# A change to a kernel

A Trainium2 kernel in raw Bass. Each change is traced through the code before it is run; then its result is given, and at the end why.

## The reference

~~~python
import numpy as np
import jax
import jax.numpy as jnp
def _softmax(x, axis=-1):
    return jax.nn.softmax(x, axis=axis)
def _gelu(x):
    return jax.nn.gelu(x, approximate=True)
def _silu(x):
    return jax.nn.silu(x)
def _sigmoid(x):
    return jax.nn.sigmoid(x)
def _layernorm(x, axis=-1, eps=1e-05):
    m = jnp.mean(x, axis=axis, keepdims=True)
    v = jnp.var(x, axis=axis, keepdims=True)
    return (x - m) / jnp.sqrt(v + eps)
def _scatter_add(tgt, idx, src, axis=0):
    return tgt.at[idx].add(src)
def _segment_sum(src, seg, n):
    return jax.ops.segment_sum(src, seg, n)
kernel_name = 'mk_seq_postln_d1_jaxref_r8_39c0b5'
def setup_inputs(seed: int=0):
    np.random.seed(seed)
    _w = jnp.asarray
    def _L0_attn_setup():
        import jax, jax.numpy as jnp
        import numpy as np
        from math import sqrt
        N_HEAD = 16
        W_SCALE = 0.02
        def _reference_tuple_inner(x, W_dq, W_uq, W_dkv, W_uk, W_uv, W_o):
            B, T, C = x.shape
            nh = N_HEAD
            hs = C // nh
            n_kvl = W_dkv.shape[0]
            k_eff = (W_dq.T @ W_uq.T @ W_uk).reshape(nh, hs, n_kvl)
            v_eff = jnp.transpose((W_uv.T @ W_o.T).reshape(n_kvl, nh, hs), (1, 0, 2))
            c_kv = x @ W_dkv.T
            q = x @ W_dq.T @ W_uq.T
            q = q.reshape(B, T, nh, hs)
            q_lat = jnp.einsum('bqhd,hdl->bhql', q, k_eff)
            attn = jnp.einsum('bhql,bkl->bhqk', q_lat, c_kv) / sqrt(hs)
            causal = jnp.tril(jnp.ones((T, T), dtype=bool))
            attn = jnp.where(causal[None, None], attn, -jnp.inf)
            attn = jax.nn.softmax(attn, axis=-1)
            y_lat = jnp.einsum('bhqk,bkl->bhql', attn, c_kv)
            y = jnp.einsum('bhql,hld->bqhd', y_lat, v_eff).reshape(B, T, C)
            return (y, c_kv)
        key = jax.random.key(seed)
        ks = jax.random.split(key, 7)
        B, T, C = (2, 256, 128)
        QL, KVL = (64, 64)
        return {'x': jax.random.normal(ks[0], (B, T, C), dtype=jnp.float32), 'W_dq': jax.random.normal(ks[1], (QL, C), dtype=jnp.float32) * W_SCALE, 'W_uq': jax.random.normal(ks[2], (C, QL), dtype=jnp.float32) * W_SCALE, 'W_dkv': jax.random.normal(ks[3], (KVL, C), dtype=jnp.float32) * W_SCALE, 'W_uk': jax.random.normal(ks[4], (C, KVL), dtype=jnp.float32) * W_SCALE, 'W_uv': jax.random.normal(ks[5], (C, KVL), dtype=jnp.float32) * W_SCALE, 'W_o': jax.random.normal(ks[6], (C, C), dtype=jnp.float32) * W_SCALE}
    _L0_attn_in = _L0_attn_setup()
    def _L0_ffn_setup():
        import jax, jax.numpy as jnp
        import numpy as np
        NUM_GROUPS = 2
        EXPERT_CAPACITY = 80
        NUM_SELECTED = 2
        key = jax.random.key(seed)
        k1, k2, k3, k4 = jax.random.split(key, 4)
        B, S, H, E, F = (4, 256, 128, 8, 512)
        return {'input_emb': jax.random.normal(k1, (B, S, H), dtype=jnp.float32), 'w_router': jax.random.normal(k2, (H, E), dtype=jnp.float32) * 0.02, 'wi': jax.random.normal(k3, (E, H, F), dtype=jnp.float32) * 0.02, 'wo': jax.random.normal(k4, (E, F, H), dtype=jnp.float32) * 0.02}
    _L0_ffn_in = _L0_ffn_setup()
    _d = {'L0_attn_x': _L0_attn_in['x'], 'L0_attn_W_dq': _L0_attn_in['W_dq'], 'L0_attn_W_uq': _L0_attn_in['W_uq'], 'L0_attn_W_dkv': _L0_attn_in['W_dkv'], 'L0_attn_W_uk': _L0_attn_in['W_uk'], 'L0_attn_W_uv': _L0_attn_in['W_uv'], 'L0_attn_W_o': _L0_attn_in['W_o'], 'L0_ffn_w_router': _L0_ffn_in['w_router'], 'L0_ffn_wi': _L0_ffn_in['wi'], 'L0_ffn_wo': _L0_ffn_in['wo']}
    _x0 = _d['L0_attn_x']
    _d['L0_attn_x'] = jax.random.normal(jax.random.fold_in(jax.random.key(seed), 1), (1, 2048, 128), dtype=_x0.dtype)
    del _x0
    return _d
def reference(L0_attn_x, L0_attn_W_dq, L0_attn_W_uq, L0_attn_W_dkv, L0_attn_W_uk, L0_attn_W_uv, L0_attn_W_o, L0_ffn_w_router, L0_ffn_wi, L0_ffn_wo):
    def _L0_attn_ref(x, W_dq, W_uq, W_dkv, W_uk, W_uv, W_o):
        import jax, jax.numpy as jnp
        import numpy as np
        from math import sqrt
        N_HEAD = 16
        W_SCALE = 0.02
        def _reference_tuple_inner(x, W_dq, W_uq, W_dkv, W_uk, W_uv, W_o):
            B, T, C = x.shape
            nh = N_HEAD
            hs = C // nh
            n_kvl = W_dkv.shape[0]
            k_eff = (W_dq.T @ W_uq.T @ W_uk).reshape(nh, hs, n_kvl)
            v_eff = jnp.transpose((W_uv.T @ W_o.T).reshape(n_kvl, nh, hs), (1, 0, 2))
            c_kv = x @ W_dkv.T
            q = x @ W_dq.T @ W_uq.T
            q = q.reshape(B, T, nh, hs)
            q_lat = jnp.einsum('bqhd,hdl->bhql', q, k_eff)
            attn = jnp.einsum('bhql,bkl->bhqk', q_lat, c_kv) / sqrt(hs)
            causal = jnp.tril(jnp.ones((T, T), dtype=bool))
            attn = jnp.where(causal[None, None], attn, -jnp.inf)
            attn = jax.nn.softmax(attn, axis=-1)
            y_lat = jnp.einsum('bhqk,bkl->bhql', attn, c_kv)
            y = jnp.einsum('bhql,hld->bqhd', y_lat, v_eff).reshape(B, T, C)
            return (y, c_kv)
        return _reference_tuple_inner(x, W_dq, W_uq, W_dkv, W_uk, W_uv, W_o)[0]
    def _L0_ffn_ref(input_emb, w_router, wi, wo):
        import jax, jax.numpy as jnp
        import numpy as np
        NUM_GROUPS = 2
        EXPERT_CAPACITY = 80
        NUM_SELECTED = 2
        B, S, H = input_emb.shape
        E = w_router.shape[1]
        G = NUM_GROUPS
        T = B * S // G
        C = EXPERT_CAPACITY
        K = NUM_SELECTED
        x = input_emb.reshape(G, T, H)
        router_logits = jnp.einsum('gth,he->gte', x.astype(jnp.float32), w_router.astype(jnp.float32))
        router_probs = jax.nn.softmax(router_logits, axis=-1)
        gate, idx = jax.lax.top_k(router_probs, K)
        mask = jax.nn.one_hot(idx, E, dtype=jnp.float32)
        mask_kt = jnp.swapaxes(mask, 1, 2).reshape(G, K * T, E)
        pos = jnp.cumsum(mask_kt, axis=1) * mask_kt - 1.0
        pos = jnp.swapaxes(pos.reshape(G, K, T, E), 1, 2)
        disp_k = jax.nn.one_hot(pos, C, dtype=jnp.float32) * mask[..., None]
        dispatch = disp_k.sum(axis=2)
        combine = jnp.einsum('gtk,gtkec->gtec', gate, disp_k)
        expert_in = jnp.einsum('gtec,gth->egch', dispatch, x)
        h = jax.nn.relu(jnp.einsum('egch,ehf->egcf', expert_in, wi))
        expert_out = jnp.einsum('egcf,efh->egch', h, wo)
        y = jnp.einsum('gtec,egch->gth', combine, expert_out)
        return y.reshape(B, S, H)
    x = L0_attn_x
    x = _layernorm(x + _L0_attn_ref(x, L0_attn_W_dq, L0_attn_W_uq, L0_attn_W_dkv, L0_attn_W_uk, L0_attn_W_uv, L0_attn_W_o), axis=-1)
    x = _layernorm(x + _L0_ffn_ref(x, L0_ffn_w_router, L0_ffn_wi, L0_ffn_wo), axis=-1)
    return x
_drawn_inputs = setup_inputs
def setup_inputs(seed=0):
    import zlib
    import numpy as np
    out = dict(_drawn_inputs(seed))
    spreads = {}
    factors = {'L0_attn_W_dq': 8.0,
     'L0_attn_W_uq': 8.0,
     'L0_attn_W_dkv': 8.0,
     'L0_attn_W_uk': 8.0,
     'L0_attn_W_uv': 8.0,
     'L0_attn_W_o': 8.0,
     'L0_ffn_w_router': 6.068,
     'L0_ffn_wi': 6.957,
     'L0_ffn_wo': 5.789}
    for name, (base, spread) in spreads.items():
        noise = np.random.default_rng([zlib.crc32(name.encode()), seed]).standard_normal(out[name].shape)
        drawn = base * np.exp(spread * noise) if base else spread * noise
        out[name] = jnp.asarray(drawn.astype(out[name].dtype))
    for name, factor in factors.items():
        out[name] = (out[name] * factor).astype(out[name].dtype)
    return out
~~~

## The kernel

This version passes the check below. Parts that the changes do not touch are left out, as marked.

~~~python
from contextlib import ExitStack
import numpy as np
import concourse.bass as bass
from concourse import mybir
P = 128
T, C = 2048, 128
HEADS, HD = 16, 8
LAT = 64
QUERIES = 512
SUPERS = T // QUERIES
TILES = T // P
QT = QUERIES // P
HG = 4
GROUPS = HEADS // HG
UNITS = SUPERS * GROUPS
PARTS = 3
COPIES = (PARTS + 2, PARTS)
SPLITS = 3
STORES = (2, 1)
MROW = 126
VC = HD + 1
PRING = 12
SRING = 3
AHEAD = 1
EARLY = 16
LEAD = 5
ITEM_WORK = 2400
RUSH, RUSH_WORK = 20, 3000
LAG = 2
BIG = -1e38
EXPERTS, FF, CAP = 8, 512, 80
MOE_GROUPS = 2
MT = TILES // MOE_GROUPS
SLOTS = EXPERTS * CAP
ZERO_ROW = SLOTS
TRASH = SLOTS + 1
IN_ROWS = TRASH + 2 * MT * P
FC = FF // P
ST = SLOTS // P
PIECE = 2
PIECES = MT // PIECE
BLENDED = 2
BT = BLENDED * PIECE
EPS = 1e-5
F32, BF16, U32 = mybir.dt.float32, mybir.dt.bfloat16, mybir.dt.uint32
ALU = mybir.AluOpType
ACT = mybir.ActivationFunctionType
AX = mybir.AxisListType
def super_of(u):
    return u // GROUPS
def unit_steps(u):
    return QT * (super_of(u) + 1)
STEPS = [(u, j) for u in range(UNITS) for j in range(unit_steps(u))]
FIRST = [sum(unit_steps(v) for v in range(u)) for u in range(UNITS + 1)]
NSTEP = len(STEPS)
def first_query(u, j):
    return P * max(0, j - QT * super_of(u))
def is_diagonal(u, j):
    return j >= QT * super_of(u)
def max_items(u):
    return [(qt, h, c) for qt in range(QT) for h in range(HG) for c in range(super_of(u) + 1)]
ITEMS_BEFORE = [0]
for _u in range(UNITS):
    ITEMS_BEFORE.append(ITEMS_BEFORE[-1] + len(max_items(_u)))
def max_step(u):
    return max(0, FIRST[u] - LEAD - 1)
def item_work(i):
    u, qt, _, c = ALL_ITEMS[i]
    return 60 + (QUERIES if c < super_of(u) else (qt + 1) * P)
def woven():
    per_step = [[] for _ in STEPS]
    i, b, work = len(ALL_ITEMS) - 1, FIRST[UNITS - 1], 0
    while i >= ITEMS_BEFORE[AHEAD] + EARLY:
        last = max_step(ALL_ITEMS[i][0])
        limit = ITEM_WORK if b >= RUSH else RUSH_WORK
# ... lines 76 to 81 left out
        i -= 1
    return [[row[len(row) * gap // 4:len(row) * (gap + 1) // 4] for gap in range(4)] for row in per_step]
ALL_ITEMS = [(u, *it) for u in range(UNITS) for it in max_items(u)]
WOVEN = woven()
for _u in range(AHEAD + 2, UNITS):
    assert ITEMS_BEFORE[_u] not in sum(sum(WOVEN[:max_step(_u - 2) + 2], []), [])
WIDE = max_step(UNITS - 1) + 2
def score_bank(n):
    return n % SRING if n < HG * WIDE else n % (2 * SRING)
def used_before(n):
    return max((m for m in range(max(0, n - 4 * SRING), n) if score_bank(m) == score_bank(n)), default=None)
def schedule():
    out = []
    for u in range(AHEAD, UNITS):
        out.append((max_step(u), "max_rows", u))
        out.append((max_step(u) + 1, "max_turn", u))
    for u in range(UNITS):
        out.append((FIRST[u + 1] - 1 + LAG, "keep_y", u))
    for s in range(SUPERS):
        b = FIRST[GROUPS * (s + 1)] + 3
        for q in range(QT):
            out.append((b + q, "y_turn", QT * s + q))
        out += [(b + 4, "norm_ln", ("attn", s)), (b + 5, "norm_out", ("attn", s)), (b + 6, "x1_turn", s), (b + 7, "logits", s)]
    for g in range(MOE_GROUPS):
        b = FIRST[2 * GROUPS * (g + 1)] + 3 + 8
        out += [(b, "top2", g), (b + 1, "count", g), (b + 1, "slots", g)]
        b += 9 if g < MOE_GROUPS - 1 else 2
        if g < MOE_GROUPS - 1:
            out += [(b, "in_turn", (g, 0)), (b + 1, "in_turn", (g, 1))]
            b += 1
        else:
            out += [(b, "one_hot", g), (b, "dispatch", (g, 0)), (b, "dispatch", (g, 1)), (b, "gated", g)]
        out.append((b + 1, "expert_h", (g, 0)))
        for e in range(EXPERTS):
            if e + 1 < EXPERTS:
                out.append((b + 3 + 2 * e, "expert_h", (g, e + 1)))
            out.append((b + 2 + 2 * e + (g == MOE_GROUPS - 1), "expert_o", (g, e)))
        b += 2 * EXPERTS + 2
        out.append((b, "send_back", g))
        if g == MOE_GROUPS - 1:
            out += [(b, "gated_turn", e) for e in range(EXPERTS)]
            out += [(b, "blend", PIECES * g + piece) for piece in range(BLENDED)]
        b = FIRST[UNITS - 1] + 1 if g < MOE_GROUPS - 1 else b + 1
        for piece in range(PIECES):
            k = PIECES * g + piece
            out += [(b, "combine", k), (b + 1, "norm_ln", ("moe", k)), (b + 2, "norm_out", ("moe", k))]
            b += 3
    return sorted(out, key=lambda x: x[0])
SCHEDULE = schedule()
LAST = max(x[0] for x in SCHEDULE)
TASKS = [[x[1:] for x in SCHEDULE if x[0] == b] for b in range(LAST + 1)]
ORDERED = [x for b in TASKS for x in b]
ITEMS_AFTER = [ITEMS_BEFORE[AHEAD] + EARLY + sum(len(gap) for row in WOVEN[:b + 1] for gap in row) for b in range(NSTEP)]
FILLED = ("max_rows", "y_turn", "norm_out", "logits", "top2", "combine")
CONSUMER = {"max_turn": "scalar", "y_turn": "vector", "x1_turn": "scalar", "logits": "vector", "count": "vector",
            "in_turn": "scalar", "dispatch": "scalar", "gated_turn": "scalar", "blend": "vector", "expert_h": "scalar", "expert_o": "vector"}
TURNS = [x for x in ORDERED if x[0] in CONSUMER]
TURN = {x: n for n, x in enumerate(TURNS)}
TAIL_TURN = sum(1 for b in TASKS[:NSTEP + LAG] for x in b if x[0] in CONSUMER)
TAIL_BANKS = (7, 0, 1, 2, 3, 4, 5)
def bank_of(n):
    return 7 if n < TAIL_TURN else TAIL_BANKS[(n - TAIL_TURN) % len(TAIL_BANKS)]
def emptied(n):
    return sum(1 for m in range(n + 1) if CONSUMER[TURNS[m][0]] == CONSUMER[TURNS[n][0]])
def inputs_from(g, e):
    name = "in_turn" if g < MOE_GROUPS - 1 else "dispatch"
    return TURN[(name, (g, ((e + 1) * CAP - 1) // QUERIES))]
def norm_count(key):
    return [x[1] for x in ORDERED if x[0] == "norm_ln"].index(key) + 1
def program(nc, x_d, wdq_d, wuq_d, wdkv_d, wuk_d, wuv_d, wo_d, router_d, wi_d, wo2_d, out_d):
    ctx = ExitStack()
    with ctx:
        def sb(name, shape, dt=F32):
            return ctx.enter_context(nc.sbuf_tensor(name, shape, dt))
        def sem(name):
            return ctx.enter_context(nc.semaphore(name))
        parts_d = [nc.dram_tensor(f"parts_{n}", (COPIES[i], C, T), BF16, kind="Internal").ap() for i, n in enumerate("kq")]
        exp_in_d = nc.dram_tensor("exp_in", (IN_ROWS, C), F32, kind="Internal").ap()
        exp_out_d = [nc.dram_tensor(f"exp_out_{g}", (SLOTS + 1, C), F32, kind="Internal").ap() for g in range(MOE_GROUPS)]
# ... lines 161 to 163 left out
        probs = sb("probs", [P, PRING, QUERIES])
        x = sb("x", [P, TILES, C])
        x1 = sb("x1", [P, TILES, C])
        yT = [sb(f"yT{g}", [P, QUERIES]) for g in range(GROUPS)]
        wi = sb("wi", [P, EXPERTS, FF])
        wo2 = sb("wo2", [P, EXPERTS, FC, C])
# ... lines 170 to 176 left out
        after = kT[:, :, :].rearrange("p h t -> p (h t)")
# ... lines 178 to 182 left out
        blended_from = gated_from + 2 * EXPERTS * BT * P
        gatedT = after[:, gated_from:blended_from].bitcast(F32).rearrange("p (e t) -> p e t", e=EXPERTS)
        blended = after[:, blended_from:blended_from + 2 * BT * C].bitcast(F32).rearrange("p (n c) -> p n c", c=C)
        router = sb("router", [C, EXPERTS])
        small = wo2[:, :, :, :].rearrange("p e f c -> p (e f c)")[:, T:2 * T]
        def early(i, rows, cols):
            return small[0:rows, i * C:i * C + cols]
        wdq, wuq, wdkv, wuk = early(0, LAT, C), early(1, C, LAT), early(2, LAT, C), early(3, C, LAT)
        wuv, wo, wuqT, woT = early(4, C, LAT), early(5, C, C), early(6, LAT, C), early(7, C, C)
        uq_uk, keffT, veff = early(8, LAT, LAT), early(9, LAT, C), early(10, LAT, C)
        qw, kw, vw = early(11, C, C), early(12, C, C), early(13, C, C)
        ident = sb("ident", [P, P])
        ident16 = sb("ident16", [P, P], BF16)
        ones16 = sb("ones16", [P, P], BF16)
        tri16 = sb("tri16", [P, P], BF16)
        later16 = sb("later16", [P, P], BF16)
        causal = sb("causal", [P, QUERIES])
        iota_e = sb("iota_e", [P, EXPERTS])
        trash1 = sb("trash1", [P, 2 * MT])
        unused = [sb(f"unused{i}", [P, QUERIES], BF16) for i in range(2)]
        part_max = [sb(f"part_max{i}", [P, QT * HG, SUPERS]) for i in range(2)]
        neg_max = sb("neg_max", [P, QT * HG])
        max16 = [sb(f"max16_{i}", [P, QT, 2, HG], BF16) for i in range(2)]
        maxT = [sb(f"maxT{i}", [2 * HG, QUERIES], BF16) for i in range(2)]
        recip = sb("recip", [P, HEADS, 1])
        res = sb("res", [P, QT, C])
        stats = sb("stats", [P, QT, 6])
        mv = sb("mv", [P, QT, 2])
        var = sb("var", [P, QT])
        lnv = sb("lnv", [P, QT])
        rs0 = sb("rs0", [P, QT])
# ... lines 214 to 237 left out
        ring = ctx.enter_context(nc.psum_tensor("ring", [P, 2 * SRING, QUERIES], F32))
        scT = [ring[:, i, :] for i in range(SRING)]
        sc = [ring[:, SRING + i, :] for i in range(SRING)]
        acc = ctx.enter_context(nc.psum_tensor("acc", [P, QUERIES], F32))
        ms = ctx.enter_context(nc.psum_tensor("ms", [P, QUERIES], F32))
        BANKS = [*scT, *sc, acc[:, :], ms[:, :]]
        s_w = sem("s_w")
        s_router = sem("s_router")
        s_x = [sem(f"s_x{i}") for i in range(SUPERS)]
        s_ffw = sem("s_ffw")
        s_const = sem("s_const")
        s_const_v = sem("s_const_v")
        s_rows = sem("s_rows")
# ... lines 251 to 258 left out
        kq_r1 = sem("kq_r1")
        kq_mid = sem("kq_mid")
        kq_lo = sem("kq_lo")
        parts_out = [sem(f"parts_out{i}") for i in range(2 * SPLITS)]
        v_made = sem("v_made")
        v_kept = sem("v_kept")
        kq_first = [sem(f"kq_first{g}") for g in range(GROUPS)]
        kq_in = [sem(f"kq_in{i}") for i in range(SUPERS)]
        sc_made = sem("sc_made")
        sc_used = sem("sc_used")
        max_done = sem("max_done")
        maxT_kept = sem("maxT_kept")
        max_in = [sem(f"max_in{i}") for i in range(2)]
        scT_made = sem("scT_made")
        exp_done = sem("exp_done")
        pv_done = sem("pv_done")
        y_kept = sem("y_kept")
        turn_made = sem("turn_made")
        empty = {"vector": sem("empty_v"), "scalar": sem("empty_s")}
        attn_kept = sem("attn_kept")
        summed = sem("summed")
        var_ready = sem("var_ready")
        rs_ready = sem("rs_ready")
        x1_done = sem("x1_done")
        lgm_done = sem("lgm_done")
        ex_done = sem("ex_done")
        mask_done = sem("mask_done")
        slots_done = sem("slots_done")
        cleared = sem("cleared")
        scattered = sem("scattered")
        numbered = sem("numbered")
# ... lines 290 to 293 left out
        o_out = sem("o_out")
        gathered = [sem(f"gathered{k}") for k in range(PIECES * MOE_GROUPS)]
        out_ready = sem("out_ready")
        s_out = sem("s_out")
        chain = sem("chain")
        def turn_bank(task):
            return BANKS[bank_of(TURN[task])]
        def take_bank(eng, task):
            n = TURN[task]
            before = [m for m in range(n) if bank_of(m) == bank_of(n)]
            if before:
                eng.wait_ge(empty[CONSUMER[TURNS[before[-1]][0]]], emptied(before[-1]))
        def kq_banks(i):
            return (sc[0], sc[1]) if i % 2 == 0 else (acc, ms)
        def moe_rows(k):
            piece = k - PIECES * (MOE_GROUPS - 1)
            if 0 <= piece < BLENDED:
                return blended[:, piece * PIECE:(piece + 1) * PIECE, :]
            return x[:, k * PIECE:(k + 1) * PIECE, :]
        def token_rows(d, a, b):
            return d[a * P:b * P, :].rearrange("(n p) c -> p n c", p=P)
        block = ctx.enter_context(nc.Block())
        @block.sync
        def _(sp):
            for dst, src in ((wuq, wuq_d), (wuk, wuk_d), (wo, wo_d), (wdq, wdq_d), (wuv, wuv_d), (wdkv, wdkv_d)):
                sp.dma_start(dst, src).then_inc(s_w, 16)
            def clear_slots():
                sp.wait_ge(s_const, 3)
                sp.dma_start(exp_in_d[0:SLOTS, :].rearrange("(n p) c -> p n c", p=P),
                             causal[:, 0:C].unsqueeze(1).to_broadcast([P, ST, C])).then_inc(cleared, 16)
                for g in range(MOE_GROUPS):
                    sp.dma_start(exp_out_d[g][ZERO_ROW:ZERO_ROW + 1, :], causal[0:1, 0:C]).then_inc(cleared, 16)
            def store_parts(i, n):
                sp.wait_ge(kq_mid, 2 * i + n + 1)
                sp.wait_ge(kq_lo, 2 * i + n + 1)
                for first in range(0, COPIES[n], PARTS):
                    count = min(PARTS, COPIES[n] - first)
                    sp.dma_start(parts_d[n].rearrange("b c t -> c b t")[:, first:first + count, i * QUERIES:(i + 1) * QUERIES],
                                 split[2 * (i % SPLITS) + n][:, 0:count, :]).then_inc(parts_out[2 * (i % SPLITS) + n], 16)
            def load_products(n, a, b, done, heads=(0, HEADS)):
                lo, hi = heads
                rows = PARTS * HD
                all_rows = parts_d[n].rearrange("b (d h) t -> (b d) h t", h=HEADS)
                dst = kT[:, :, a * QUERIES:b * QUERIES] if n == 0 else qT[a % 2][:, :, :]
                for turn in range(PARTS):
                    first = turn * HD if n == 0 else 0
                    sp.dma_start(dst[turn * rows:(turn + 1) * rows, lo:hi, :],
                                 all_rows[first:first + rows, lo:hi, a * QUERIES:b * QUERIES]).then_inc(done, 16)
# ... lines 342 to 354 left out
            for n in range(2):
                sp.wait_ge(*((s_rows, 2) if n == 0 else (q_rows, 1)))
                sp.wait_ge(parts_out[2 + n], 16 * STORES[n])
                load_products(n, 1, 2, kq_in[1])
            sp.wait_ge(s_rows, SUPERS)
            for i in range(2, SUPERS):
                for n in range(2):
# ... lines 362 to 366 left out
            for b in range(LAST + 1):
                if b == FIRST[GROUPS]:
                    for i in range(SUPERS):
                        sp.wait_ge(parts_out[2 * (i % SPLITS) + 1], 16 * STORES[1] * (i // SPLITS + 1))
                    sp.wait_ge(v_made, SUPERS)
                    sp.dma_start(wi[:, :, :], wi_d.rearrange("e h f -> h e f")).then_inc(s_ffw, 16)
                    sp.dma_start(wo2[:, :, :, :], wo2_d.rearrange("e (f p) h -> p e f h", p=P)).then_inc(s_ffw, 16)
                for name, arg in TASKS[b]:
                    if name == "max_turn" and arg in (GROUPS + 1, 2 * GROUPS + 1):
                        s = super_of(arg) + 1
                        sp.wait_ge(scT_made, HG * FIRST[GROUPS * (s - 1)])
                        load_products(1, s, s + 1, kq_in[s])
                    if name == "expert_o" and arg[1] in (EXPERTS // 2 - 1, EXPERTS - 1):
                        g, e = arg
                        e0 = e + 1 - EXPERTS // 2
                        sp.wait_ge(o_kept, EXPERTS * g + e + 1)
                        sp.dma_start(exp_out_d[g][e0 * CAP:(e + 1) * CAP, :].rearrange("(e p) h -> p e h", p=CAP),
                                     x[0:CAP, g * MT + e0:g * MT + e + 1, :]).then_inc(o_out, 16)
                    if name == "slots" and arg < MOE_GROUPS - 1:
                        sp.wait_ge(scattered, 16 * 2 * MT)
                        sp.dma_start(ein, exp_in_d[0:SLOTS, :].rearrange("(n p) c -> p n c", p=P)).then_inc(ein_in, 16)
                    if name == "norm_out" and arg[0] == "moe":
                        k = arg[1]
                        sp.wait_ge(out_ready, k + 1)
                        sp.dma_start(token_rows(out_d, k * PIECE, (k + 1) * PIECE),
                                     moe_rows(k)).then_inc(s_out, 16)
            sp.wait_ge(s_out, 16 * PIECES * MOE_GROUPS)
        @block.gpsimd
        def _(pool):
            nc.gpsimd.memset(ident[:, :], 0.0).then_inc(s_const, 1)
            nc.gpsimd.memset(ones16[:, :], 1.0).then_inc(s_const, 1)
            nc.gpsimd.memset(causal[:, :], 0.0).then_inc(s_const, 1)
            pool.wait_ge(s_const, 3)
            nc.gpsimd.affine_select(out=ident[:, :], in_=ident[:, :], compare_op=ALU.not_equal, fill=1.0, base=0,
                                    pattern=[[-1, P]], channel_multiplier=1).then_inc(s_const, 1)
            pool.wait_ge(s_const, 4)
            nc.gpsimd.tensor_copy(ident16[:, :], ident[:, :]).then_inc(s_const, 1)
            nc.gpsimd.affine_select(out=tri16[:, :], in_=ones16[:, :], compare_op=ALU.is_ge, fill=0.0, base=0,
                                    pattern=[[1, P]], channel_multiplier=-1).then_inc(s_const, 1)
            nc.gpsimd.memset(later16[:, :], 0.0).then_inc(s_const, 1)
            pool.wait_ge(s_const, 7)
            nc.gpsimd.affine_select(out=later16[:, :], in_=later16[:, :], compare_op=ALU.is_ge, fill=BIG, base=0,
                                    pattern=[[1, P]], channel_multiplier=-1).then_inc(s_const, 1)
            tri = causal[:, QUERIES - P:QUERIES]
            nc.gpsimd.affine_select(out=tri, in_=tri, compare_op=ALU.is_ge, fill=BIG, base=0,
                                    pattern=[[-1, P]], channel_multiplier=1).then_inc(s_const, 1)
            one_pair = 0x3F803F80
            def fill_k(i):
                rows = kT[P // 2:P, :, i * QUERIES:(i + 1) * QUERIES].bitcast(U32)
                nc.gpsimd.memset(rows, one_pair).then_inc(s_rows, 1)
            pool.wait_ge(s_const, 9)
            fill_k(0)
            fill_k(1)
            nc.gpsimd.memset(qT[1][P // 2:P, :, :].bitcast(U32), 0).then_inc(q_rows, 1)
            for i in range(2, SUPERS):
                fill_k(i)
            pool.wait_ge(s_rows, SUPERS)
            pool.wait_ge(q_rows, 1)
            nc.gpsimd.iota(iota_e[:, :], [[1, EXPERTS]], base=0, channel_multiplier=0,
                           allow_small_or_imprecise_dtypes=True).then_inc(s_const, 1)
            nc.gpsimd.iota(trash1[:, :], [[P, 2 * MT]], base=TRASH + 1, channel_multiplier=1,
                           allow_small_or_imprecise_dtypes=True).then_inc(s_const, 1)
            def scatter(g):
                pool.wait_ge(slots_done, g + 1)
                pool.wait_ge(cleared, 16 * (1 + MOE_GROUPS))
                for n in range(2 * MT):
                    pool.indirect_dma_start(exp_in_d[:, :], bass.IndirectOffsetOnAxis(slot_in[:, n:n + 1], 0),
                                            x1[:, g * MT + n % MT, :], None).then_inc(scattered, 16)
            def gather(g):
                pool.wait_ge(o_out, 16 * 2 * (g + 1))
                if g:
                    pool.wait_ge(out_ready, PIECES * g)
                last = g == MOE_GROUPS - 1
                for i in range(BT if last else 0, MT):
                    for choice in range(2):
                        dst = back2[:, i, :] if choice else back2[:, i - BT, :] if last else x[:, g * MT + i, :]
                        n = choice * MT + i
                        pool.indirect_dma_start(dst, None, exp_out_d[g][:, :], bass.IndirectOffsetOnAxis(slot_out[:, n:n + 1], 0)
                                                ).then_inc(gathered[PIECES * g + i // PIECE], 16)
            for b in range(LAST + 1):
                for name, arg in TASKS[b]:
                    if name == "slots" and arg < MOE_GROUPS - 1:
                        scatter(arg)
                    if name == "norm_ln" and arg[0] == "attn" and arg[1] < SUPERS - 1:
                        k = arg[1]
                        pool.wait_ge(attn_kept, k + 1)
                        nc.gpsimd.tensor_tensor(res[:, :, :], res[:, :, :], x[:, k * QT:(k + 1) * QT, :], ALU.add).then_inc(summed, 1)
                    if name == "one_hot":
                        pool.wait_ge(scT_made, HG * NSTEP)
                        nc.gpsimd.iota(numbers, [[1, SLOTS]], base=1, channel_multiplier=0,
                                       allow_small_or_imprecise_dtypes=True).then_inc(numbered, 1)
                    if name == "send_back":
                        gather(arg)
        @block.scalar
        def _(act):
            for i in range(SUPERS):
                act.dma_start(x[:, i * QT:(i + 1) * QT, :], token_rows(x_d, i * QT, (i + 1) * QT)).then_inc(s_x[i], 16)
            act.dma_start(router[:, :], router_d).then_inc(s_router, 16)
            nc.scalar.preload_act_table_set("natural_log_exp_and_others")
            for i in range(SUPERS):
                for n in range(2):
                    k = 2 * i + n
# ... lines 469 to 478 left out
                nc.scalar.activation(v[:, i * QT:(i + 1) * QT, :, 0:HD],
                                     scT[2][:, :].rearrange("p (n h d) -> p n h d", n=QT, h=HEADS), ACT.Copy).then_inc(v_kept, 1)
            def keep_maxT(u, bank):
                if u >= 2:
                    act.wait_ge(max_in[u % 2], 16 * (u // 2))
                nc.scalar.activation(maxT[u % 2][:, :], bank.bitcast(BF16)[0:2 * HG, 0:QUERIES], ACT.Copy).then_inc(maxT_kept, 1)
            def max_to_rows(u):
                act.wait_ge(maxT_kept, u + 1)
                g = u % GROUPS
                act.dma_start(qT[super_of(u) % 2][MROW:MROW + 2, g * HG:(g + 1) * HG, :], maxT[u % 2][:, :]).then_inc(max_in[u % 2], 16)
            for u in range(AHEAD):
                act.wait_ge(w_made, 4 + u)
                keep_maxT(u, ms[:, :])
                max_to_rows(u)
            def exps(b):
# ... lines 494 to 496 left out
                for n in range(HG * b, HG * b + HG, both):
                    act.wait_ge(scT_made, n + both)
                    if n >= PRING:
                        act.wait_ge(pv_done, (n - PRING) // HG + 1)
                    at, bank = n % PRING, score_bank(n)
                    if both == 2:
                        nc.scalar.activation(probs[:, at:at + 2, 0:width], ring[:, bank:bank + 2, 0:width], ACT.Exp).then_inc(exp_done, 2)
                    else:
                        nc.scalar.activation(probs[:, at, 0:width], ring[:, bank, 0:width], ACT.Exp).then_inc(exp_done, 1)
            for b in range(LAST + 1):
                if b < NSTEP:
                    exps(b)
                for name, arg in TASKS[b]:
                    if name == "keep_y":
                        act.wait_ge(pv_done, FIRST[arg + 1])
                        if arg >= GROUPS:
                            act.wait_ge(turn_made, TURN[("y_turn", QT * super_of(arg) - 1)] + 1)
                        nc.scalar.activation(yT[arg % GROUPS][:, :], acc[:, :], ACT.Copy).then_inc(y_kept, 1)
                    if name == "max_turn":
                        act.wait_ge(turn_made, TURN[(name, arg)] + 1)
# ... lines 517 to 534 left out
                    if name == "in_turn":
                        act.wait_ge(turn_made, TURN[(name, arg)] + 1)
                        act.wait_ge(turn_made, TURN[("logits", 2 * arg[0] + 1)] + 1)
                        n = (QT, 1)[arg[1]] * P
                        nc.scalar.activation(einT[:, arg[1] * QUERIES:arg[1] * QUERIES + n], turn_bank((name, arg))[:, 0:n],
# ... lines 540 to 556 left out
        def _(dve):
# ... lines 558 to 560 left out
            def next_item():
                row_max(items[0])
                items[0] += 1
            def link(ins):
                made[0] += 1
                result = made[0]
                ins.then_inc(chain, 1)
                if may_fill[0] and items[0] < items[1]:
                    next_item()
                dve.wait_ge(chain, result)
            nc.vector.memset(v[:, :, :, HD:VC], 1.0).then_inc(s_const_v, 1)
            nc.vector.memset(qT[0][P // 2:P, :, :].bitcast(U32), 0).then_inc(q_rows0, 1)
            def by_value(w):
                return w.rearrange("p (h d) -> p d h", d=HD)
# ... lines 575 to 585 left out
            def keep_xT(i):
                dve.wait_ge(xT_made, i + 1)
                nc.vector.tensor_copy(xT[:, i * QUERIES:(i + 1) * QUERIES], scT[i % 2][:, :]).then_inc(xT_kept, 1)
            keep_xT(0)
            for i in range(SUPERS):
# ... lines 591 to 598 left out
                for n in range(2):
                    dve.wait_ge(kq_mid, 2 * i + n + 1)
                    nc.vector.tensor_tensor(parts[n][:, 2, :], rest[n], parts[n][:, 1, :], ALU.subtract).then_inc(kq_lo, 1)
            dve.wait_ge(kq_r1, 2 * SUPERS)
            nc.vector.memset(acc[:, :], 0.0).then_inc(s_const_v, 1)
            def row_max(i):
                u, qt, h, c = ALL_ITEMS[i]
                dve.wait_ge(sc_made, i + 1)
                dst = part_max[u % 2][:, qt * HG + h, c:c + 1]
                if c < super_of(u):
                    nc.vector.tensor_reduce(dst, sc[i % SRING][:, :], AX.X, ALU.max).then_inc(sc_used, 1)
                else:
                    w = (qt + 1) * P
                    if i >= 2:
                        dve.wait_ge(sc_used, i - 1)
                    nc.vector.tensor_tensor_reduce(unused[i % 2][:, 0:w], sc[i % SRING][:, 0:w], causal[:, QUERIES - w:QUERIES], 1.0, 3 * BIG,
                                                   ALU.add, ALU.max, dst).then_inc(sc_used, 1)
            def max_rows(u):
                dve.wait_ge(sc_used, ITEMS_BEFORE[u + 1])
                if u >= 2:
                    if u < 2 + AHEAD:
                        dve.wait_ge(w_made, 4 + u - 2)
                    else:
                        dve.wait_ge(turn_made, TURN[("max_turn", u - 2)] + 1)
                link(nc.vector.tensor_reduce(neg_max[:, :], part_max[u % 2][:, :, 0:super_of(u) + 1], AX.X, ALU.max, negate=True))
                m = max16[u % 2]
                nm = neg_max[:, :].rearrange("p (q h) -> p q h", q=QT)
                link(nc.vector.tensor_copy(m[:, :, 0, :], nm))
                nc.vector.tensor_tensor(m[:, :, 1, :], nm, m[:, :, 0, :], ALU.subtract).then_inc(max_done, 1)
            dve.wait_ge(s_const, 11)
            for u in range(AHEAD):
                for i in range(ITEMS_BEFORE[u], ITEMS_BEFORE[u + 1]):
                    row_max(i)
                max_rows(u)
            for _ in range(EARLY):
                next_item()
            def moments(rows, n):
                for q in range(n):
                    ins = nc.vector.bn_stats(stats[:, q, :], rows[:, q, :])
                link(ins)
                for q in range(n):
                    ins = nc.vector.bn_aggr(mv[:, q, :], stats[:, q, :])
                link(ins)
            def y_turn(tile):
                s, q = divmod(tile, QT)
                bank = turn_bank(("y_turn", tile)).rearrange("p (h e) -> p h e", h=HEADS)
                dve.wait_ge(turn_made, TURN[("y_turn", tile)] + 1)
                link(nc.vector.reciprocal(recip[:, :, :], bank[:, :, HD:VC]))
                r = res[:, q, :]
                made[0] += 1
                nc.vector.tensor_tensor(r.rearrange("p (h d) -> p h d", h=HEADS), bank[:, :, 0:HD],
                                        recip[:, :, :].to_broadcast([P, HEADS, HD]), ALU.mult).then_inc(chain, 1)
                dve.wait_ge(chain, made[0])
                nc.vector.sem_inc(empty["vector"], 1)
                if q == QT - 1:
                    nc.vector.sem_inc(attn_kept, 1)
            def norm_out(kind, k):
                n = norm_count((kind, k))
                tiles = QT if kind == "attn" else PIECE
                root, h, step = rs[:, 0:tiles], rs0[:, 0:tiles], nt[:, 0:tiles]
                dve.wait_ge(rs_ready, 2 * n)
# ... lines 660 to 666 left out
                for q in range(tiles):
# ... lines 668 to 672 left out
                    if q == tiles - 1:
                        ins.then_inc(x1_done if kind == "attn" else out_ready, 1)
            def highest(s):
                tiles = range((s % 2) * QT, (s % 2 + 1) * QT)
                for i in tiles:
                    ins = nc.vector.max(top[:, i, :], lg[:, i, :])
                link(ins)
                for i in tiles:
                    ins = nc.vector.max_index(top_i[:, i, :], top[:, i, :], lg[:, i, :])
                link(ins)
# ... lines 683 to 741 left out
            def one_hot(g):
                dve.wait_ge(numbered, 1)
                for i in range(MT):
                    one = first_hot[i] if i < BT else hot[i]
                    link(nc.vector.tensor_scalar(one, numbers, slot[:, i:i + 1], None, ALU.is_equal))
                    nc.vector.scalar_tensor_tensor(hot[i], numbers, slot[:, MT + i:MT + i + 1], one,
                                                   ALU.is_equal, ALU.add).then_inc(hots_made, 1)
            def gated_hot(g):
                for i in range(BT):
                    link(nc.vector.tensor_scalar(gated[i], numbers, slot[:, MT + i:MT + i + 1], gate[:, 1, i:i + 1],
                                                 ALU.is_equal, ALU.mult))
                    nc.vector.scalar_tensor_tensor(gated[i], first_hot[i], gate[:, 0, i:i + 1], gated[i],
                                                   ALU.mult, ALU.add).then_inc(gated_made, 1)
# ... lines 755 to 799 left out
        def _(pe):
            pe.wait_ge(s_const, 4)
            pe.wait_ge(s_w, 16 * 6)
            nc.tensor.transpose(sc[0][0:LAT, 0:C], wuq, ident[:, :])
            nc.tensor.transpose(sc[0][:, C:2 * C], wo, ident[:, :])
            nc.tensor.matmul(sc[1][0:LAT, 0:LAT], wuq, wuk, start=True, stop=True).then_inc(w_made, 1)
            def turn_x(i):
                pe.wait_ge(s_x[i], 16)
                if i >= 2:
                    pe.wait_ge(xT_kept, i - 1)
                for q in range(QT):
                    ins = nc.tensor.transpose(scT[i % 2][:, q * P:(q + 1) * P], x[:, i * QT + q, :], ident[:, :])
                ins.then_inc(xT_made, 1)
# ... lines 813 to 815 left out
            nc.tensor.matmul(ms[0:LAT, 0:C], uq_uk, wdq, start=True, stop=True)
            nc.tensor.matmul(ms[0:LAT, C:2 * C], wuv, woT, start=True, stop=True).then_inc(w_made, 1)
            turn_x(1)
            pe.wait_ge(w_kept, 6)
            nc.tensor.matmul(sc[2][:, 0:C], wdkv, keffT, start=True, stop=True)
            nc.tensor.matmul(sc[2][:, C:2 * C], wdkv, veff, start=True, stop=True).then_inc(w_made, 1)
            pe.wait_ge(w_kept, 8)
            for i in range(SUPERS):
                pe.wait_ge(xT_kept, i + 1)
                xt = xT[:, i * QUERIES:(i + 1) * QUERIES]
                for n, w in enumerate((kw, qw)):
                    if i >= 2:
                        pe.wait_ge(kq_r1, 2 * (i - 2) + n + 1)
                    nc.tensor.matmul(kq_banks(i)[n][:, :], w, xt, start=True, stop=True).then_inc(kq_made, 1)
                if i:
                    pe.wait_ge(v_kept, i)
# ... lines 832 to 837 left out
            def scores_for_max(i):
                u, qt, h, c = ALL_ITEMS[i]
                s, head = super_of(u), u % GROUPS * HG + h
                if i == ITEMS_BEFORE[u] and s == 0:
                    pe.wait_ge(kq_first[u], 16 * 2 * PARTS)
                if i == ITEMS_BEFORE[u] and s and u == s * GROUPS:
                    pe.wait_ge(kq_in[s], 16 * 2 * PARTS)
                if i >= SRING:
                    pe.wait_ge(sc_used, i - SRING + 1)
                w = QUERIES if c < s else (qt + 1) * P
                nc.tensor.matmul(sc[i % SRING][:, 0:w], qT[s % 2][0:MROW, head, qt * P:(qt + 1) * P],
                                 kT[0:MROW, head, c * QUERIES:c * QUERIES + w], start=True, stop=True).then_inc(sc_made, 1)
            def turn_max(u, bank):
                pe.wait_ge(max_done, u + 1)
                for q in range(QT):
                    ins = nc.tensor.transpose(bank.bitcast(BF16)[0:2 * HG, q * P:(q + 1) * P],
                                              max16[u % 2][:, q, :, :].rearrange("p a h -> p (a h)"), ident16[:, :])
                return ins
            def scores(b, h):
                u, j = STEPS[b]
                s, off = super_of(u), first_query(u, j)
                if j == 0 and h == 0:
                    pe.wait_ge(max_in[u % 2], 16 * (u // 2 + 1))
                n = HG * b + h
                bank = ring[:, score_bank(n), :]
                if used_before(n) is not None:
                    pe.wait_ge(exp_done, used_before(n) + 1)
                head = u % GROUPS * HG + h
                ins = nc.tensor.matmul(bank[:, 0:QUERIES - off], kT[:, head, j * P:(j + 1) * P],
                                       qT[s % 2][:, head, off:QUERIES], start=True, stop=True, skip_group_check=True)
                if is_diagonal(u, j):
                    ins = nc.tensor.matmul(bank[:, 0:P], ident16[:, :], later16[:, :], start=False, stop=True,
                                           skip_group_check=True)
                ins.then_inc(scT_made, 1)
            def attn_v(b):
                u, j = STEPS[b]
                off = first_query(u, j)
                pe.wait_ge(exp_done, HG * (b + 1))
                if j == 0 and u:
                    pe.wait_ge(y_kept, u)
                for h in range(HG):
                    head = u % GROUPS * HG + h
                    ins = nc.tensor.matmul(acc[32 * h:32 * h + VC, off:QUERIES], v[:, j, head, :],
                                           probs[:, (HG * b + h) % PRING, 0:QUERIES - off],
                                           start=(j == 0), stop=(j == unit_steps(u) - 1), skip_group_check=True)
                ins.then_inc(pv_done, 1)
            pe.wait_ge(kq_r1, 2 * SUPERS - 2)
            pe.wait_ge(s_const, 9)
            for u in range(AHEAD):
                for i in range(ITEMS_BEFORE[u], ITEMS_BEFORE[u + 1]):
                    scores_for_max(i)
                if u:
                    pe.wait_ge(maxT_kept, u)
                else:
                    pe.wait_ge(kq_r1, 2 * SUPERS)
                turn_max(u, ms[:, :]).then_inc(w_made, 1)
            for i in range(ITEMS_BEFORE[AHEAD], ITEMS_BEFORE[AHEAD] + EARLY):
                scores_for_max(i)
            pe.wait_ge(v_kept, SUPERS)
            pe.wait_ge(s_const_v, 2)
            pe.wait_ge(maxT_kept, AHEAD)
            def task(name, arg):
                t = (name, arg)
                if name not in CONSUMER:
                    return
                take_bank(pe, t)
                bank = turn_bank(t)
                if name == "max_turn":
                    ins = turn_max(arg, bank)
                if name == "y_turn":
                    s, q = divmod(arg, QT)
                    pe.wait_ge(y_kept, GROUPS * (s + 1))
                    for g in range(GROUPS):
                        ins = nc.tensor.transpose(bank[:, g * P:(g + 1) * P], yT[g][:, q * P:(q + 1) * P], ident[:, :])
                if name == "x1_turn":
                    pe.wait_ge(x1_done, arg + 1)
                    for q in range(QT):
                        ins = nc.tensor.transpose(bank[:, q * P:(q + 1) * P], x1[:, arg * QT + q, :], ident[:, :])
                if name == "logits":
                    pe.wait_ge(empty["scalar"], emptied(TURN[("x1_turn", arg)]))
                    pe.wait_ge(s_router, 16)
                    for q in range(QT):
# ... lines 920 to 967 left out
            for b in range(LAST + 1):
# ... lines 969 to 980 left out
                if b == NSTEP + LAG:
                    pe.wait_ge(exp_done, HG * NSTEP)
                for t in TASKS[b]:
                    task(*t)
NAMES = ["L0_attn_x", "L0_attn_W_dq", "L0_attn_W_uq", "L0_attn_W_dkv", "L0_attn_W_uk", "L0_attn_W_uv", "L0_attn_W_o",
         "L0_ffn_w_router", "L0_ffn_wi", "L0_ffn_wo"]
def kernel(**inputs):
# ... lines 988 to 991 left out
    for name in NAMES:
# ... lines 993 to 996 left out
        args.append(nc.dram_tensor(f"in_{name}", a.shape, mybir.dt.from_np(a.dtype), kind="ExternalInput").ap())
    out = nc.dram_tensor("out_y", (T, C), F32, kind="ExternalOutput").ap()
# ... lines 999 to 1002 left out
~~~

## The check

Each version is built for the chip and then run in the instruction-level simulator with its race detector on. The run must end, and the outputs must be finite and agree with the reference within bounds. A version can fail by a data race, a semaphore race, a deadlock, NaN or inf, wrong values, a read of memory that it has not written, or a refusal by the build. The simulator fills memory that was never written with NaN and refuses most reads of bytes that still belong to an earlier tile.

## Change 1, to the kernel above

~~~diff
--- before.py
+++ after.py
@@ -57,6 +57,8 @@
     return P * max(0, j - QT * super_of(u))
 def is_diagonal(u, j):
     return j >= QT * super_of(u)
+def masked_tiles(b):
+    return sum(1 for u, j in STEPS[:b] if is_diagonal(u, j))
 def max_items(u):
     return [(qt, h, c) for qt in range(QT) for h in range(HG) for c in range(super_of(u) + 1)]
 ITEMS_BEFORE = [0]
@@ -195,7 +197,6 @@
         ident16 = sb("ident16", [P, P], BF16)
         ones16 = sb("ones16", [P, P], BF16)
         tri16 = sb("tri16", [P, P], BF16)
-        later16 = sb("later16", [P, P], BF16)
         causal = sb("causal", [P, QUERIES])
         iota_e = sb("iota_e", [P, EXPERTS])
         trash1 = sb("trash1", [P, 2 * MT])
@@ -271,6 +272,7 @@
         max_in = [sem(f"max_in{i}") for i in range(2)]
         scT_made = sem("scT_made")
         exp_done = sem("exp_done")
+        masked = sem("masked")
         pv_done = sem("pv_done")
         y_kept = sem("y_kept")
         turn_made = sem("turn_made")
@@ -403,10 +405,6 @@
             nc.gpsimd.tensor_copy(ident16[:, :], ident[:, :]).then_inc(s_const, 1)
             nc.gpsimd.affine_select(out=tri16[:, :], in_=ones16[:, :], compare_op=ALU.is_ge, fill=0.0, base=0,
                                     pattern=[[1, P]], channel_multiplier=-1).then_inc(s_const, 1)
-            nc.gpsimd.memset(later16[:, :], 0.0).then_inc(s_const, 1)
-            pool.wait_ge(s_const, 7)
-            nc.gpsimd.affine_select(out=later16[:, :], in_=later16[:, :], compare_op=ALU.is_ge, fill=BIG, base=0,
-                                    pattern=[[1, P]], channel_multiplier=-1).then_inc(s_const, 1)
             tri = causal[:, QUERIES - P:QUERIES]
             nc.gpsimd.affine_select(out=tri, in_=tri, compare_op=ALU.is_ge, fill=BIG, base=0,
                                     pattern=[[-1, P]], channel_multiplier=1).then_inc(s_const, 1)
@@ -414,7 +412,7 @@
             def fill_k(i):
                 rows = kT[P // 2:P, :, i * QUERIES:(i + 1) * QUERIES].bitcast(U32)
                 nc.gpsimd.memset(rows, one_pair).then_inc(s_rows, 1)
-            pool.wait_ge(s_const, 9)
+            pool.wait_ge(s_const, 7)
             fill_k(0)
             fill_k(1)
             nc.gpsimd.memset(qT[1][P // 2:P, :, :].bitcast(U32), 0).then_inc(q_rows, 1)
@@ -443,7 +441,16 @@
                         n = choice * MT + i
                         pool.indirect_dma_start(dst, None, exp_out_d[g][:, :], bass.IndirectOffsetOnAxis(slot_out[:, n:n + 1], 0)
                                                 ).then_inc(gathered[PIECES * g + i // PIECE], 16)
+            def mask_probs(b):
+                u, j = STEPS[b]
+                pool.wait_ge(exp_done, HG * (b + 1))
+                at = HG * b % PRING
+                tri = probs[:, at:at + HG, 0:P]
+                nc.gpsimd.affine_select(out=tri, in_=tri, compare_op=ALU.is_ge, fill=0.0, base=0,
+                                        pattern=[[0, HG], [1, P]], channel_multiplier=-1).then_inc(masked, 1)
             for b in range(LAST + 1):
+                if b < NSTEP and is_diagonal(*STEPS[b]):
+                    mask_probs(b)
                 for name, arg in TASKS[b]:
                     if name == "slots" and arg < MOE_GROUPS - 1:
                         scatter(arg)
@@ -625,7 +632,7 @@
                 nm = neg_max[:, :].rearrange("p (q h) -> p q h", q=QT)
                 link(nc.vector.tensor_copy(m[:, :, 0, :], nm))
                 nc.vector.tensor_tensor(m[:, :, 1, :], nm, m[:, :, 0, :], ALU.subtract).then_inc(max_done, 1)
-            dve.wait_ge(s_const, 11)
+            dve.wait_ge(s_const, 9)
             for u in range(AHEAD):
                 for i in range(ITEMS_BEFORE[u], ITEMS_BEFORE[u + 1]):
                     row_max(i)
@@ -865,14 +872,13 @@
                 head = u % GROUPS * HG + h
                 ins = nc.tensor.matmul(bank[:, 0:QUERIES - off], kT[:, head, j * P:(j + 1) * P],
                                        qT[s % 2][:, head, off:QUERIES], start=True, stop=True, skip_group_check=True)
-                if is_diagonal(u, j):
-                    ins = nc.tensor.matmul(bank[:, 0:P], ident16[:, :], later16[:, :], start=False, stop=True,
-                                           skip_group_check=True)
                 ins.then_inc(scT_made, 1)
             def attn_v(b):
                 u, j = STEPS[b]
                 off = first_query(u, j)
                 pe.wait_ge(exp_done, HG * (b + 1))
+                if is_diagonal(u, j):
+                    pe.wait_ge(masked, masked_tiles(b + 1))
                 if j == 0 and u:
                     pe.wait_ge(y_kept, u)
                 for h in range(HG):
@@ -882,7 +888,7 @@
                                            start=(j == 0), stop=(j == unit_steps(u) - 1), skip_group_check=True)
                 ins.then_inc(pv_done, 1)
             pe.wait_ge(kq_r1, 2 * SUPERS - 2)
-            pe.wait_ge(s_const, 9)
+            pe.wait_ge(s_const, 7)
             for u in range(AHEAD):
                 for i in range(ITEMS_BEFORE[u], ITEMS_BEFORE[u + 1]):
                     scores_for_max(i)
~~~

### Trace

1. The hunks, in order.
 - `masked_tiles(b)` is new: it counts diagonal steps in `STEPS[:b]`.
 - `later16` loses its SBUF tile.
 - A semaphore `masked` is added.
 - On gpsimd the memset and select of `later16`, and the `s_const` wait between them, are gone. The wait before `fill_k(0)` moves from 9 to 7.
 - `mask_probs(b)` is new on gpsimd. It waits on `exp_done`, rewrites `probs[:, at:at+4, 0:128]` in place, and increments `masked`. It is called first in each `b` whose step is diagonal.
 - The vector wait on `s_const` moves from 11 to 9.
 - `scores` drops the second, accumulating matmul into the ring bank.
 - `attn_v` waits on `masked` for diagonal steps.
 - The tensor engine's wait on `s_const` moves from 9 to 7.

2. `s_const`, recounted. Three memsets give 3, the `ident` select 4, the `ident16` copy 5, `tri16` 6, and the `causal` select 7. The two iotas give 8 and 9. The tensor engine's 7 therefore covers `ident16` and `causal`, and the vector engine's 9 is the full total. Only gpsimd increments the semaphore. Did the removed `pool.wait_ge(s_const, 7)` order anything else? The `causal` select reads bytes from the memset that `pool.wait_ge(s_const, 3)` already covers, and `tri16` reads `ones16` under the same wait. `clear_slots` reads columns 0:128 of `causal` while the select writes 384:512, so they are disjoint. Waits inside the omitted ranges cannot be counted here.

3. Ring slots. `at = HG * b % PRING` parses as `(4*b) % 12`, giving 0, 4, 8, 0 and so on, so `at + 4` never exceeds 12. `exps(b)` places head h at `n % PRING` with `n = 4b + h`, which are the same four slots. `attn_v` reads `(HG * b + h) % PRING`, again the same. The paired exponentials near the tail use `at:at + 2` and increment by 2, so `exp_done >= 4(b+1)` still means that all four heads of step b are done.

4. Mask geometry. `scores` puts keys on partitions (`kT[:, head, j*P:...]` is stationary) and queries from `off` on columns. At b = 0, u = 0 and j = 0, so off = 0 and columns 0:128 are queries 0..127 against keys 0..127. At j = 3, off = 384 and width is 128, so the masked block is the whole row. In super 3, u = 12, j = 12 gives off = 0 and queries 1536.. against keys 1536... The select value is `column - partition`, kept where it is at least 0, so key <= query survives. The pattern `[[0, HG], [1, P]]` matches the [128, 4, 128] view, with step 0 over heads. Later columns lie wholly in the past of the queries. The removed `later16` held 0 where column >= partition and BIG elsewhere, which is the same triangle. The denominator comes from the ones column of `v` over the same zeroed `probs`, so it agrees.

5. Is `probs` ordered between three engines? Scalar writes, then `pool.wait_ge(exp_done, HG * (b + 1))` precedes the select. The tensor engine waits for both `exp_done` and `masked_tiles(b + 1)`. For b = 0 that is 1; for b = 3, 4; for b = 4 (u = 1, j = 0) 5; for b = 20 (u = 4, j = 4) 17, since the 16 steps of super 0 are all diagonal. Pool masks in rising b, one increment each, so the counts match. Overwriting slot 0 at n = 12 waits `pv_done >= 1`, and that matmul had waited for the mask. No write can pass the select. The operand is fp32 SBUF, legal for gpsimd.

6. Could gpsimd's other waits hold a mask back for ever? With units of 4, 8, 12 and 16 steps, FIRST[4] = 16, FIRST[8] = 48, FIRST[12] = 96, NSTEP = 160.
 - `norm_ln` attn 0 is at b = 23 and waits on `attn_kept`, fed by `y_turn` at 19..22. Masks 20..23 are issued before it. Attn 1 is at 55, needing turns at 51..54, before masks 56..59. Attn 2 is at 103, before masks 108..111.
 - `scatter(0)` is at b = 60 and needs `slots` of b = 60. Mask 59 precedes it in the queue and the next is 68.
 - `gather(0)` is at b = 87 and needs `o_out` 32, whose last `expert_o` is at 85. Masks 80..83 precede it and the next is 92.
 - `one_hot` is past NSTEP, after the last mask at 159.
 Everything each wait needs belongs to tasks at that b or earlier. On the tensor engine those sit behind `attn_v` calls of no later step, hence behind masks already queued. The tensor loop's exact interleaving is partly left out, but the schedule's `LAG` of 2 only moves `attn_v` later. No cycle appears.

7. PSUM after the removed matmul. `scores` now ends with one matmul, start and stop both true, and `ins.then_inc(scT_made, 1)` attaches to it. The increment still rides on the producer, and every column that the exponential reads is written by it.

8. Values before the mask. `row_max` still adds `causal`, so the subtracted maximum covers only past keys. The exponential now sees future scores minus that maximum, possibly positive. Could it reach inf? With weights at 0.16 the scores have a spread near 12 after the division by sqrt(8), varying with head and query. Overflow needs a future key about 88 above the best past key. In later tiles at least 128 earlier keys hold the maximum up. The first few queries of tile 0 have one to a few past keys, where differences of 40 to 60 are plausible and 88 sits far in the tail. Large finite values are replaced, not multiplied, by `fill=0.0`, so they leave no trace. An inf would also be replaced, though a strict check on the way could notice it. This stays a residual risk.

9. `later16` has no remaining printed use, and `tri16` is untouched. One semaphore more is small, and SBUF shrinks.

10. Weighing. The riskiest new access is the in-place select on `probs`. It is closed by `pe.wait_ge(masked, masked_tiles(b + 1))` together with the `pv_done` wait in `exps`. The gpsimd queue order shows no cycle, and the counts of `s_const` agree. What remains is overflow in the unmasked exponential for the earliest queries, unlikely at these magnitudes, and unseen waits. A pass is forecast.

Verdict before the run: it passes the check (chance of passing: 80 in 100).

### Result

The version produced NaN or inf.

~~~text
NonfiniteError: dt.float32@ring_set:[[3072, 128], [1, 512]]_acted has 1 nonfinite elements, 0.00152587890625%
~~~

## Trying a fix

Step 8 found it. The message's one nonfinite element is 1 of 128 × 512, or 0.00152587890625%, in the `_acted` result read from `ring`. Finite `exps` results need future keys bounded in the subtracted maximum, without letting them drown past keys; the `causal` fill in `row_max` sets both.

~~~diff
--- before.py
+++ after.py
@@ -407,5 +407,5 @@
                                     pattern=[[1, P]], channel_multiplier=-1).then_inc(s_const, 1)
             tri = causal[:, QUERIES - P:QUERIES]
-            nc.gpsimd.affine_select(out=tri, in_=tri, compare_op=ALU.is_ge, fill=BIG, base=0,
+            nc.gpsimd.affine_select(out=tri, in_=tri, compare_op=ALU.is_ge, fill=-64.0, base=0,
                                     pattern=[[-1, P]], channel_multiplier=1).then_inc(s_const, 1)
             one_pair = 0x3F803F80
~~~

`row_max` now yields the larger of the past maximum and the future maximum less 64, so a future exponent stays near or below 64. The shift cancels in softmax. A future lead of 100 leaves the best past key about exp(-36), well inside fp32; trouble starts near a lead of 135. Counts and space stay unchanged. An unprinted wait for the old `s_const` total, or a later fault that the overflow hid, remains possible. Chance of passing: 77 in 100.

The patched version passed the check.

The run confirms that a `causal` fill of -64.0 keeps the exponentials finite with the late mask in place; the patched version was not run on a chip. It cures the fault and gives up no part of the change and no overlap. It bounds future exponents near 64, but past keys can underflow once a future lead grows far beyond 100. The quoted 135 is not where the best past key underflows: at that lead it still gives about exp(-71), and it leaves fp32's normal range only near a lead of 64 + 87 = 151. At about 135, only past keys some 16 or more below the best one do so. The run tests neither number.

## Why change 1 failed

The rule comes from the check: a version can fail by NaN or inf, and the result of an activation such as `ACT.Exp` counts on the way, not only the output. Before the change the removed lines protected `exps`: `nc.tensor.matmul(bank[:, 0:P], ident16[:, :], later16[:, :], start=False, ...)` added BIG to each entry whose key comes after its query, so `ACT.Exp` returned 0 there.

On a chip (not run) the masked element would likely be replaced by `fill=0.0` before the tensor engine reads it, so the result should survive. Likely only the checker objects.

The trace in hindsight. Step 8 reached the right place and dismissed it: "88 sits far in the tail" and "This stays a residual risk". Its spread near 12 recounts to 12.4 from weights of 0.16, but it then judged single differences. It left out the number of draws, 16 heads times the first queries times over a hundred future keys each. It had itself noted that the spread differs by query and head, but it did not carry this into its estimate: a query and head with a wide spread and one kept key can reach 88 far more easily than the average.

No printed line of the changed version bounds a future score: `row_max` uses `causal` with BIG, and `scores` adds nothing. That, with the check's stated failure by NaN or inf, showed the exposure before any run.

Step 8 also foresaw that a strict check on the way could notice an inf. Step 10 then named the select on `probs` the riskiest access and called the overflow unlikely; that ranking was the error. The patched version leaves the ordering of `probs` as it was and passes. The counts in steps 2, 5 and 6 recount correctly.

To carry over. When a causal mask moves from before an exponential to after it, check that the subtracted maximum also bounds the entries masked later. If it covers only the kept ones, count how many masked scores are drawn against the fp32 limit near 88, rows with one kept key first. A bound that takes in the masked entries must still leave the kept ones clear of underflow.
